# A change to a kernel

A Trainium2 kernel in Tile for eight cores. Each change is traced through the code before it is run; then its result is given, and at the end why.

## The inputs

From the reference program:

~~~python
kernel_name = 'mk_audio_tower_d1_tok_audfeat512_r4_a30714'
~~~

The reference program's inputs, by name, type and shape, before any split over the cores:

~~~text
x: bfloat16 [64, 375, 128]
L0_tok_W: bfloat16 [128, 2048]
L0_tok_b: bfloat16 [128]
L0_attn_w_qkv: bfloat16 [128, 384]
L0_attn_w_out: bfloat16 [128, 128]
L0_attn_b_out: bfloat16 [128]
L0_ffn_w1: bfloat16 [64, 128, 256]
L0_ffn_b1: bfloat16 [64, 256]
L0_ffn_w2: bfloat16 [64, 256, 128]
L0_ffn_b2: bfloat16 [64, 128]
L0_ffn_router_w: bfloat16 [128, 64]
L0_ffn_router_b: bfloat16 [64]
~~~

## The kernel

This version passes the check below.

~~~python
import numpy as np
import ml_dtypes
from concourse import mybir
BF = mybir.dt.bfloat16
F32 = mybir.dt.float32
AF = mybir.ActivationFunctionType
OP = mybir.AluOpType
AX = mybir.AxisListType
NP = 4
NT = 46
TOK = 368
E = 64
H = 256
D = 128
def input_shard_spec():
    return {"x": (("core_a", "core_b", "hbm"), None, None)}
def _consts():
    bf = ml_dtypes.bfloat16
    ident = np.eye(128, dtype=np.float32)
    kmask = np.zeros((128, 8, NT), np.float32)
    for h in range(8):
        kmask[16 * h:16 * h + 16, h, :] = 0.25
    vmask = np.zeros((128, 34), np.float32)
    vmask[0:46, 0:16] = 1.0
    vmask[46:92, 16:32] = 1.0
    vmask[0:46, 32] = 1.0
    vmask[46:92, 33] = 1.0
    allc = np.concatenate([ident, kmask.reshape(128, -1), vmask], axis=1)
    return allc.astype(bf)
def kernel(tc, ins, outs):
    nc = tc.nc
    x, out = ins["x"], outs[0]
    ctab = nc.inline_tensor(_consts(), name="ctab")
    NC_ = 128 + 8 * NT + 34
    with tc.sbuf_pool(name="big", bufs=1) as big, tc.sbuf_pool(name="wk", bufs=2) as wk:
        cst = big.tile([128, NC_], BF, name="cst")
        ident = cst[:, 0:128]
        kmask = cst[:, 128:128 + 8 * NT]
        vmask = cst[:, 128 + 8 * NT:NC_]
        X = big.tile([96, NP, 8, 128], BF, name="X")
        xT = [big.tile([128, 1032], BF, name=f"xT{j}") for j in range(NP)]
        xTv = [t[:, 0:1024].rearrange("d (r s m) -> d r s m", r=8, s=2) for t in xT]
        nc.vector.memset(X[64:96, 3, :, :], 0.0)
        for j in range(NP):
            nc.gpsimd.memset(xT[j][:, 0:1024].rearrange("d (a m) -> d a m", m=64)[:, :, 48:64], 0.0)
            nc.gpsimd.memset(xT[j][:, 1024:1032], 0.0)
        xf = x[:, :, :].flatten().rearrange("(r d) -> r d", d=128)
        def load_x(b, eng):
            j, s = divmod(b, 2)
            if b < 7:
                src = xf[375 * b:375 * b + 384, :].rearrange("(m r) d -> m r d", r=8)
                eng.dma_start(out=X[48 * s:48 * s + 48, j], in_=src)
            else:
                src = xf[375 * b:375 * b + 256, :].rearrange("(m r) d -> m r d", r=8)
                eng.dma_start(out=X[48:80, j], in_=src)
                src = xf[375 * b + 256:375 * b + 368, :].rearrange("(m r) d -> m r d", r=8)
                eng.dma_start(out=X[80:94, j], in_=src)
                src = xf[375 * b + 368:375 * b + 375, :].rearrange("(m r) d -> m r d", r=7)
                eng.dma_start(out=X[94:95, j, 0:7], in_=src)
        Wsb = big.tile([128, 2048], BF, name="Wsb")
        nc.scalar.dma_start(out=cst[:], in_=ctab[:, :])
        load_x(0, nc.sync)
        load_x(1, nc.scalar)
        for i in range(2):
            nc.sync.dma_start(out=Wsb[:, 1024 * i:1024 * i + 1024], in_=ins["L0_tok_W"][:, 1024 * i:1024 * i + 1024])
        for b in range(2, 8):
            load_x(b, nc.sync if b % 2 == 0 else nc.scalar)
        wqkv = big.tile([128, 384], BF, name="wqkv")
        nc.sync.dma_start(out=wqkv[:], in_=ins["L0_attn_w_qkv"][:, :])
        wout = big.tile([128, 128], BF, name="wout")
        nc.sync.dma_start(out=wout[:], in_=ins["L0_attn_w_out"][:, :])
        brow = big.tile([1, 2, 128], BF, name="brow")
        nc.sync.dma_start(out=brow[:, 0], in_=ins["L0_tok_b"][:].unsqueeze(0))
        nc.sync.dma_start(out=brow[:, 1], in_=ins["L0_attn_b_out"][:].unsqueeze(0))
        rw = big.tile([128, E], BF, name="rw")
        nc.sync.dma_start(out=rw[:], in_=ins["L0_ffn_router_w"][:, :])
        rbrow = big.tile([1, E], BF, name="rbrow")
        nc.sync.dma_start(out=rbrow[:], in_=ins["L0_ffn_router_b"][:].unsqueeze(0))
        b2sb = big.tile([E, D], BF, name="b2sb")
        nc.sync.dma_start(out=b2sb[:], in_=ins["L0_ffn_b2"][:, :])
        w1 = big.tile([128, E, H], BF, name="w1")
        w2 = big.tile([128, E, 2, D], BF, name="w2")
        w1d, w2d, b1d = ins["L0_ffn_w1"], ins["L0_ffn_w2"], ins["L0_ffn_b1"]
        nc.sync.dma_start(out=w1[127:128, :, :], in_=b1d[:, :].unsqueeze(0))
        lrows = []
        for k in range(8):
            lrow = wk.tile([1, 8, H], BF, name="lrow", bufs=3)
            nc.sync.dma_start(out=lrow[:], in_=w1d[8 * k:8 * k + 8, 127:128, :].rearrange("e d h -> d e h"))
            lrows.append(lrow)
            sl = slice(8 * k, 8 * k + 8)
            nc.sync.dma_start(out=w1[0:112, sl], in_=w1d[sl, 0:112, :].rearrange("e d h -> d e h"))
            nc.sync.dma_start(out=w1[112:127, sl], in_=w1d[sl, 112:127, :].rearrange("e d h -> d e h"))
            nc.sync.dma_start(out=w2[:, sl], in_=w2d[sl].rearrange("e (p c) d -> p e c d", c=2))
        ones = big.tile([1, 128], BF, name="ones")
        nc.vector.memset(ones[:], 1.0)
        nc.scalar.preload_act_table_set("natural_log_exp_and_others")
        Vbd = [big.tile([92, 2, 4, 34], BF, name=f"Vbd{j}") for j in range(NP)]
        for j in range(NP):
            nc.vector.tensor_copy(
                Vbd[j][:, :, :, 32:34].rearrange("p s g c -> p (s g) c"),
                vmask[0:92, 32:34].unsqueeze(1).to_broadcast([92, 8, 2]))
        x2 = [big.tile([128, 128], BF, name=f"x2_{j}") for j in range(NP)]
        for j in range(NP):
            nc.vector.memset(x2[j][:, 127:128], 1.0)
        rlast = big.tile([1, E], BF, name="rlast")
        nc.sync.dma_start(out=rlast[:], in_=ins["L0_ffn_router_w"][127:128, :])
        x2T = big.tile([128, NP, 2, NT], BF, name="x2T")
        h2 = [big.tile([128, 128], F32, name=f"h2_{j}") for j in range(NP)]
        lg = big.tile([128, NP, E], F32, name="lg")
        WT = big.tile([128, 16, 128], BF, name="WT")
        comb = big.tile([128, NP, E], BF, name="comb")
        combT = big.tile([E, NP, 2, NT], BF, name="combT")
        ysb = big.tile([128, NP, 2, 64], BF, name="ysb")
        nc.gpsimd.memset(ysb[:], 0.0)
        def rstd_of(mv, name):
            r = wk.tile([128, 1], F32, name=name + "l", bufs=4)
            nc.vector.tensor_scalar(r[:], mv[:, 1:2], 1e-5, None, op0=OP.add)
            r1 = wk.tile([128, 1], F32, name=name + "m", bufs=4)
            nc.scalar.activation(r1[:], r[:], AF.Ln)
            r2 = wk.tile([128, 1], F32, name=name + "e", bufs=4)
            nc.scalar.activation(r2[:], r1[:], AF.Exp, scale=-0.5)
            return r2
        with tc.psum_pool(name="ph", bufs=1) as ph, tc.psum_pool(name="pw", bufs=4) as pw:
            hps = [ph.tile([128, 128], F32, name=f"hps{j}") for j in range(NP)]
            pr = pw.tile([128, 512], F32, name="p", tag="p")
            nc.tensor.matmul(pr[:, 0:E], ones[:], rlast[:], start=True, stop=True)
            rwp = big.tile([128, E], BF, name="rwp")
            nc.vector.tensor_tensor(rwp[:], rw[:], pr[:, 0:E], op=OP.subtract)
            nc.sync.dma_start(out=rwp[127:128, :], in_=rbrow[:])
            def xpose_x(j):
                pt = pw.tile([128, 8, 96], BF, name="p", tag="p")
                for r in range(8):
                    nc.tensor.transpose(pt[:, r], X[:, j, r, :], ident[0:96, 0:96])
                pv = pt[:].rearrange("d r (s m) -> d r s m", s=2)
                nc.scalar.copy(xTv[j][:, 0:4, :, 0:48], pv[:, 0:4])
                nc.vector.tensor_copy(xTv[j][:, 4:8, :, 0:48], pv[:, 4:8])
                nc.vector.memset(xTv[j][:, 7, :, 46:47], 0.0)
            def xpose_w(i):
                pt = pw.tile([128, 4, 128], BF, name="p", tag="p")
                Wv = Wsb[:].rearrange("e (d p) -> e p d", p=16)
                for q in range(4):
                    nc.tensor.transpose(pt[:, q], Wv[:, 4 * i + q, :], ident[:, :])
                if i % 2 == 0:
                    nc.scalar.copy(WT[:, 4 * i:4 * i + 4], pt[:])
                else:
                    nc.vector.tensor_copy(WT[:, 4 * i:4 * i + 4], pt[:])
            xpose_x(0)
            for i in range(4):
                xpose_w(i)
            for j in range(1, NP):
                xpose_x(j)
            for j in range(NP):
                nc.tensor.matmul(hps[j][:], ones[:], brow[:, 0], start=True, stop=False)
                for p in range(16):
                    r, off = p % 8, p // 8
                    nc.tensor.matmul(hps[j][:], xT[j][:, 128 * r + off:128 * r + off + 128], WT[:, p], start=False, stop=(p == 15))
                st = wk.tile([128, 6], F32, name="st", bufs=4)
                nc.vector.bn_stats(st[:], hps[j][:])
                mv = wk.tile([128, 2], F32, name="mv", bufs=4)
                nc.vector.bn_aggr(mv[:], st[:])
                rs = rstd_of(mv, "a")
                hn = wk.tile([128, 128], BF, name="hn", bufs=4)
                nc.vector.tensor_scalar(hn[:], hps[j][:], mv[:, 0:1], rs[:], op0=OP.subtract, op1=OP.mult)
                pt = pw.tile([128, 128], BF, name="p", tag="p")
                nc.tensor.transpose(pt[:], hn[:], ident[:, :])
                hnT = wk.tile([128, 2, 64], BF, name="hnT", bufs=4)
                nc.scalar.copy(hnT[:].rearrange("p s n -> p (s n)"), pt[:])
                hnd = wk.tile([128, 2, 2, NT], BF, name="hnd", bufs=4)
                nc.vector.tensor_copy(
                    hnd[:], pt[:].rearrange("p (s n) -> p s n", s=2)[:, :, 0:NT].unsqueeze(2).to_broadcast([128, 2, 2, NT]))
                pq = pw.tile([128, 512], F32, name="p", tag="p")
                nc.tensor.matmul(pq[:, 0:128], wqkv[:, 0:128], hnT[:].rearrange("p s n -> p (s n)"), start=True, stop=True)
                nc.tensor.matmul(pq[:, 128:256], wqkv[:, 128:256], hnT[:].rearrange("p s n -> p (s n)"), start=True, stop=True)
                for s in range(2):
                    nc.tensor.matmul(pq[0:92, 256 + 128 * s:384 + 128 * s],
                                     hnd[:, s].rearrange("p a n -> p (a n)"),
                                     wqkv[:, 256:384], start=True, stop=True)
                qk = wk.tile([128, 256], BF, name="qk", bufs=4)
                nc.scalar.copy(qk[:], pq[:, 0:256])
                nc.vector.tensor_tensor(
                    Vbd[j][:, :, :, 0:32].rearrange("p s g c -> p (s g) c"),
                    pq[0:92, 256:512].rearrange("p (a c) -> p a c", c=32),
                    vmask[0:92, 0:32].unsqueeze(1).to_broadcast([92, 8, 32]), op=OP.mult)
                Kbd = wk.tile([128, 2, 8, NT], BF, name="Kbd", bufs=2)
                for s in range(2):
                    nc.vector.tensor_tensor(
                        Kbd[:, s],
                        qk[:, 128 + 64 * s:128 + 64 * s + NT].unsqueeze(1).to_broadcast([128, 8, NT]),
                        kmask.rearrange("p (h k) -> p h k", h=8), op=OP.mult)
                ps = pw.tile([128, 8, NT], F32, name="p", tag="p")
                for s in range(2):
                    nc.tensor.matmul(ps[64 * s:64 * s + 64].rearrange("p h k -> p (h k)"),
                                     qk[:, 64 * s:64 * s + 64], Kbd[:, s].rearrange("p h k -> p (h k)"),
                                     start=True, stop=True)
                mx = wk.tile([128, 8], F32, name="mx", bufs=4)
                nc.vector.tensor_reduce(mx[:], ps[:], op=OP.max, axis=AX.X)
                sx = wk.tile([128, 8, NT], F32, name="sx", bufs=2)
                nc.vector.tensor_tensor(sx[:], ps[:], mx[:].unsqueeze(2).to_broadcast([128, 8, NT]), op=OP.subtract)
                P = wk.tile([128, 8 * NT], BF, name="P", bufs=2)
                nc.scalar.activation(P[:], sx[:].rearrange("p h k -> p (h k)"), AF.Exp)
                pp = pw.tile([92, 4, 128], BF, name="p", tag="p")
                for g in range(4):
                    nc.tensor.transpose(pp[:, g], P[:, 92 * g:92 * g + 92], ident[:, :])
                PT = wk.tile([92, 4, 128], BF, name="PT", bufs=2)
                nc.scalar.copy(PT[:], pp[:])
                po = pw.tile([128, 4, 34], F32, name="p", tag="p")
                for s in range(2):
                    for g in range(4):
                        nc.tensor.matmul(po[64 * s:64 * s + 64, g], PT[:, g, 64 * s:64 * s + 64], Vbd[j][:, s, g],
                                         start=True, stop=True, skip_group_check=True)
                ri = wk.tile([128, 4, 2], F32, name="ri", bufs=4)
                nc.vector.reciprocal(ri[:], po[:, :, 32:34])
                on = wk.tile([128, 8, 16], BF, name="on", bufs=4)
                nc.vector.tensor_tensor(
                    on[:].rearrange("p (g a) c -> p g a c", g=4),
                    po[:, :, 0:32].rearrange("p g (a c) -> p g a c", a=2),
                    ri[:].unsqueeze(3).to_broadcast([128, 4, 2, 16]), op=OP.mult)
                pt = pw.tile([128, 128], BF, name="p", tag="p")
                nc.tensor.transpose(pt[:], on[:].rearrange("p h c -> p (h c)"), ident[:, :])
                oT = wk.tile([128, 128], BF, name="oT", bufs=4)
                nc.scalar.copy(oT[:], pt[:])
                nc.tensor.matmul(hps[j][:], ones[:], brow[:, 1], start=False, stop=False, skip_group_check=True)
                nc.tensor.matmul(hps[j][:], oT[:], wout[:], start=False, stop=True, skip_group_check=True)
                st = wk.tile([128, 6], F32, name="st2", bufs=4)
                nc.vector.bn_stats(st[:], hps[j][:])
                mv = wk.tile([128, 2], F32, name="mv2", bufs=4)
                nc.vector.bn_aggr(mv[:], st[:])
                rs = rstd_of(mv, "b")
                nc.vector.tensor_scalar(x2[j][:, 0:127], hps[j][:, 0:127], mv[:, 0:1], rs[:], op0=OP.subtract, op1=OP.mult)
                pt = pw.tile([128, 2, 64], BF, name="p", tag="p")
                nc.tensor.transpose(pt[:].rearrange("p s n -> p (s n)"), x2[j][:], ident[:, :])
                x2s = wk.tile([128, 128], BF, name="x2s", bufs=4)
                nc.scalar.copy(x2s[:], pt[:].rearrange("p s n -> p (s n)"))
                nc.vector.tensor_copy(x2T[:, j], pt[:, :, 0:NT])
                nc.scalar.copy(h2[j][:], hps[j][:])
                pl = pw.tile([128, E], F32, name="p", tag="p")
                nc.tensor.matmul(pl[:], x2s[:], rwp[:], start=True, stop=True)
                nc.vector.tensor_copy(lg[:, j], pl[:])
            lm = wk.tile([128, NP], F32, name="lm")
            nc.vector.tensor_reduce(lm[:], lg[:], op=OP.max, axis=AX.X)
            e1 = wk.tile([128, NP, E], F32, name="e1")
            nc.vector.tensor_tensor(e1[:], lg[:], lm[:].unsqueeze(2).to_broadcast([128, NP, E]), op=OP.subtract)
            nc.scalar.activation(e1[:], e1[:], AF.Exp)
            sm = wk.tile([128, NP], F32, name="sm")
            nc.vector.tensor_reduce(sm[:], e1[:], op=OP.add, axis=AX.X)
            rsm = wk.tile([128, NP], F32, name="rsm")
            nc.vector.reciprocal(rsm[:], sm[:])
            z = wk.tile([128, NP, E], F32, name="z")
            nc.vector.scalar_tensor_tensor(z[:], e1[:], -1.0, rsm[:].unsqueeze(2).to_broadcast([128, NP, E]), op0=OP.add, op1=OP.mult)
            nc.scalar.activation(z[:], z[:], AF.Exp)
            nl = wk.tile([128, NP, E], F32, name="nl")
            nc.vector.tensor_scalar(nl[:], lg[:], -1.0, None, op0=OP.mult)
            for j in range(NP):
                for rnd in range(3):
                    m8 = wk.tile([128, 8], F32, name="m8", bufs=4)
                    nc.vector.max(m8[:], nl[:, j])
                    if rnd == 2:
                        nc.vector.memset(m8[:, 6:8], 3.0e38)
                    nc.vector.match_replace(nl[:, j], m8[:], nl[:, j], -3.0e38)
            cw = wk.tile([128, NP, E], F32, name="cw")
            nc.vector.scalar_tensor_tensor(cw[:], nl[:], -1.0e38, z[:], op0=OP.is_gt, op1=OP.mult)
            cs = wk.tile([128, NP], F32, name="cs")
            nc.vector.tensor_reduce(cs[:], cw[:], op=OP.add, axis=AX.X)
            rcs = wk.tile([128, NP], F32, name="rcs")
            nc.vector.reciprocal(rcs[:], cs[:])
            nc.vector.tensor_tensor(comb[:], cw[:], rcs[:].unsqueeze(2).to_broadcast([128, NP, E]), op=OP.mult)
            pc = pw.tile([E, NP, 2, 64], BF, name="p", tag="p")
            for j in range(NP):
                nc.tensor.transpose(pc[:, j].rearrange("p s n -> p (s n)"), comb[:, j], ident[:, :])
            nc.vector.tensor_copy(combT[:].rearrange("p j s n -> p (j s) n"),
                                  pc[:, :, :, 0:NT].rearrange("p j s n -> p (j s) n"))
        with tc.psum_pool(name="py", bufs=1) as py, tc.psum_pool(name="pf", bufs=2) as pf:
            y = py.tile([128, TOK], F32, name="y")
            x2f = x2T[:].rearrange("p j s n -> p (j s n)")
            combf = combT[:].rearrange("p j s n -> p (j s n)")
            lbs = []
            for k in range(8):
                lb = wk.tile([128, 8, H], BF, name="lb", bufs=2)
                nc.gpsimd.partition_broadcast(lb[:].rearrange("p e h -> p (e h)"), lrows[k][:].rearrange("p e h -> p (e h)"))
                lbs.append(lb)
                for q in range(2):
                    sl = slice(8 * k + 4 * q, 8 * k + 4 * q + 4)
                    nc.vector.tensor_tensor(w1[0:127, sl], w1[0:127, sl], lb[0:127, 4 * q:4 * q + 4], op=OP.subtract)
            cbs = []
            for k in range(8):
                crow = wk.tile([1, 8, TOK], BF, name="crow", bufs=2)
                nc.sync.dma_start(out=crow[:], in_=combf[8 * k:8 * k + 8, :])
                cb = wk.tile([128, 8, TOK], BF, name="cb", bufs=4)
                nc.gpsimd.partition_broadcast(cb[:].rearrange("p e t -> p (e t)"), crow[:].rearrange("p e t -> p (e t)"))
                cbs.append(cb)
            nc.tensor.matmul(y[:], b2sb[:], combf, start=True, stop=False)
            for e in range(E):
                hh = pf.tile([128, 2, 512], F32, name="hh")
                for c in range(2):
                    nc.tensor.matmul(hh[:, c, 0:TOK], w1[:, e, :].rearrange("d (p c) -> d c p", c=2)[:, c], x2f,
                                     start=True, stop=True)
                g = wk.tile([128, 2, TOK], BF, name="g", bufs=6)
                nc.scalar.activation(g[:], hh[:, :, 0:TOK], AF.Gelu)
                g2 = wk.tile([128, 2, TOK], BF, name="g2", bufs=4)
                nc.vector.tensor_tensor(g2[:], g[:], cbs[e // 8][:, e % 8].unsqueeze(1).to_broadcast([128, 2, TOK]), op=OP.mult)
                for c in range(2):
                    nc.tensor.matmul(y[:], w2[:, e, c], g2[:, c], start=False, stop=(e == E - 1 and c == 1))
            nc.scalar.copy(ysb[:].rearrange("p j s n -> p (j s) n")[:, :, 0:NT], y[:].rearrange("p (a n) -> p a n", n=NT))
            po = pf.tile([128, NP, 128], BF, name="po")
            osb = big.tile([128, NP, 128], BF, name="osb")
            for j in range(NP):
                nc.tensor.transpose(po[:, j], ysb[:, j].rearrange("p s n -> p (s n)"), ident[:, :])
                nc.vector.tensor_tensor(osb[:, j], po[:, j], h2[j][:], op=OP.add)
        every = big.tile([128, 8, NP * 128], BF, name="every")
        with tc.collective(replica_groups=[list(range(8))], shared_outs=[every[:]], sems=1) as cc:
            (recv,) = cc.sems
            inc = cc.remote_dma_broadcast_einops(every[:], osb[:].rearrange("p j d -> p (j d)"), remote_sem=recv, repeat="R p f -> S p R f")
            cc.wait_inc(recv, inc, acquire=[every[:]])
        ov = out[:, :, :].rearrange("(r j s) n d -> s n r j d", r=8, j=NP) if len(out.shape) == 3 else \
            out[:, :].rearrange("(r j s n) d -> s n r j d", r=8, j=NP, s=2)
        for s in range(2):
            for r in range(8):
                (nc.sync if r % 2 else nc.scalar).dma_start(
                    out=ov[s, :, r], in_=every[64 * s:64 * s + NT, r].rearrange("n (j d) -> n j d", j=NP))
~~~

## The check

Each version is built for the chip and then run in the instruction-level simulator with its race detector on. The run must end, and the outputs must be finite and agree with the reference within bounds. A version can fail by a data race, a semaphore race, a deadlock, NaN or inf, wrong values, a read of memory that it has not written, or a refusal by the build. The simulator fills memory that was never written with NaN and refuses most reads of bytes that still belong to an earlier tile. Tile gives a tile its slot at its first write; tiles of one tag take their slots in the order in which the code first writes them, while other ready work may be reordered; a deadlock over slots is found when the kernel is built.

## Change 1, to the kernel above

~~~diff
--- before.py
+++ after.py
@@ -32,7 +32,9 @@
     x, out = ins["x"], outs[0]
     ctab = nc.inline_tensor(_consts(), name="ctab")
     NC_ = 128 + 8 * NT + 34
-    with tc.sbuf_pool(name="big", bufs=1) as big, tc.sbuf_pool(name="wk", bufs=2) as wk:
+    ET = mybir.EngineType
+    with tc.sbuf_pool(name="big", bufs=1) as big, tc.sbuf_pool(name="wk", bufs=2) as wk, \
+            tc.manual_schedule(engines={ET.PE, ET.Activation, ET.DVE, ET.Pool, ET.SP}):
         cst = big.tile([128, NC_], BF, name="cst")
         ident = cst[:, 0:128]
         kmask = cst[:, 128:128 + 8 * NT]
@@ -40,47 +42,43 @@
         X = big.tile([96, NP, 8, 128], BF, name="X")
         xT = [big.tile([128, 1032], BF, name=f"xT{j}") for j in range(NP)]
         xTv = [t[:, 0:1024].rearrange("d (r s m) -> d r s m", r=8, s=2) for t in xT]
-        nc.vector.memset(X[64:96, 3, :, :], 0.0)
-        for j in range(NP):
-            nc.gpsimd.memset(xT[j][:, 0:1024].rearrange("d (a m) -> d a m", m=64)[:, :, 48:64], 0.0)
-            nc.gpsimd.memset(xT[j][:, 1024:1032], 0.0)
         xf = x[:, :, :].flatten().rearrange("(r d) -> r d", d=128)
-        def load_x(b, eng):
-            j, s = divmod(b, 2)
-            if b < 7:
-                src = xf[375 * b:375 * b + 384, :].rearrange("(m r) d -> m r d", r=8)
-                eng.dma_start(out=X[48 * s:48 * s + 48, j], in_=src)
-            else:
-                src = xf[375 * b:375 * b + 256, :].rearrange("(m r) d -> m r d", r=8)
-                eng.dma_start(out=X[48:80, j], in_=src)
-                src = xf[375 * b + 256:375 * b + 368, :].rearrange("(m r) d -> m r d", r=8)
-                eng.dma_start(out=X[80:94, j], in_=src)
-                src = xf[375 * b + 368:375 * b + 375, :].rearrange("(m r) d -> m r d", r=7)
-                eng.dma_start(out=X[94:95, j, 0:7], in_=src)
         Wsb = big.tile([128, 2048], BF, name="Wsb")
-        nc.scalar.dma_start(out=cst[:], in_=ctab[:, :])
-        load_x(0, nc.sync)
-        load_x(1, nc.scalar)
-        for i in range(2):
-            nc.sync.dma_start(out=Wsb[:, 1024 * i:1024 * i + 1024], in_=ins["L0_tok_W"][:, 1024 * i:1024 * i + 1024])
-        for b in range(2, 8):
-            load_x(b, nc.sync if b % 2 == 0 else nc.scalar)
         wqkv = big.tile([128, 384], BF, name="wqkv")
-        nc.sync.dma_start(out=wqkv[:], in_=ins["L0_attn_w_qkv"][:, :])
         wout = big.tile([128, 128], BF, name="wout")
-        nc.sync.dma_start(out=wout[:], in_=ins["L0_attn_w_out"][:, :])
         brow = big.tile([1, 2, 128], BF, name="brow")
-        nc.sync.dma_start(out=brow[:, 0], in_=ins["L0_tok_b"][:].unsqueeze(0))
-        nc.sync.dma_start(out=brow[:, 1], in_=ins["L0_attn_b_out"][:].unsqueeze(0))
         rw = big.tile([128, E], BF, name="rw")
-        nc.sync.dma_start(out=rw[:], in_=ins["L0_ffn_router_w"][:, :])
         rbrow = big.tile([1, E], BF, name="rbrow")
-        nc.sync.dma_start(out=rbrow[:], in_=ins["L0_ffn_router_b"][:].unsqueeze(0))
+        rlast = big.tile([1, E], BF, name="rlast")
         b2sb = big.tile([E, D], BF, name="b2sb")
-        nc.sync.dma_start(out=b2sb[:], in_=ins["L0_ffn_b2"][:, :])
         w1 = big.tile([128, E, H], BF, name="w1")
         w2 = big.tile([128, E, 2, D], BF, name="w2")
         w1d, w2d, b1d = ins["L0_ffn_w1"], ins["L0_ffn_w2"], ins["L0_ffn_b1"]
+        def xrows(b, n):
+            return xf[375 * b:375 * b + n, :].rearrange("(m r) d -> m (r d)", r=8)
+        def load_x1(s, j):
+            nc.sync.dma_start(out=X[48 * s:48 * s + 48, j].rearrange("m r d -> m (r d)"), in_=xrows(2 * j + s, 384))
+        nc.vector.memset(X[64:96, 3, :, :], 0.0)
+        nc.scalar.dma_start(out=cst[:], in_=ctab[:, :])
+        nc.scalar.dma_start(out=Wsb[:, 0:1024], in_=ins["L0_tok_W"][:, 0:1024])
+        nc.scalar.dma_start(out=Wsb[:, 1024:2048], in_=ins["L0_tok_W"][:, 1024:2048])
+        for j in range(3):
+            load_x1(0, j)
+            load_x1(1, j)
+        load_x1(0, 3)
+        nc.sync.dma_start(out=X[48:80, 3].rearrange("m r d -> m (r d)"), in_=xrows(7, 256))
+        nc.sync.dma_start(out=X[80:94, 3].rearrange("m r d -> m (r d)"),
+                          in_=xf[2625 + 256:2625 + 368, :].rearrange("(m r) d -> m (r d)", r=8))
+        nc.sync.dma_start(out=X[94:95, 3, 0:7].rearrange("m r d -> m (r d)"),
+                          in_=xf[2625 + 368:3000, :].rearrange("(m r) d -> m (r d)", r=7))
+        nc.gpsimd.dma_start(out=brow[:, 0], in_=ins["L0_tok_b"][:].unsqueeze(0))
+        nc.gpsimd.dma_start(out=wqkv[:], in_=ins["L0_attn_w_qkv"][:, :])
+        nc.gpsimd.dma_start(out=brow[:, 1], in_=ins["L0_attn_b_out"][:].unsqueeze(0))
+        nc.gpsimd.dma_start(out=wout[:], in_=ins["L0_attn_w_out"][:, :])
+        nc.gpsimd.dma_start(out=rw[:], in_=ins["L0_ffn_router_w"][:, :])
+        nc.gpsimd.dma_start(out=rlast[:], in_=ins["L0_ffn_router_w"][127:128, :])
+        nc.gpsimd.dma_start(out=rbrow[:], in_=ins["L0_ffn_router_b"][:].unsqueeze(0))
+        nc.gpsimd.dma_start(out=b2sb[:], in_=ins["L0_ffn_b2"][:, :])
         nc.sync.dma_start(out=w1[127:128, :, :], in_=b1d[:, :].unsqueeze(0))
         lrows = []
         for k in range(8):
@@ -91,52 +89,50 @@
             nc.sync.dma_start(out=w1[0:112, sl], in_=w1d[sl, 0:112, :].rearrange("e d h -> d e h"))
             nc.sync.dma_start(out=w1[112:127, sl], in_=w1d[sl, 112:127, :].rearrange("e d h -> d e h"))
             nc.sync.dma_start(out=w2[:, sl], in_=w2d[sl].rearrange("e (p c) d -> p e c d", c=2))
+        nc.scalar.preload_act_table_set("natural_log_exp_and_others")
         ones = big.tile([1, 128], BF, name="ones")
         nc.vector.memset(ones[:], 1.0)
-        nc.scalar.preload_act_table_set("natural_log_exp_and_others")
-        Vbd = [big.tile([92, 2, 4, 34], BF, name=f"Vbd{j}") for j in range(NP)]
-        for j in range(NP):
-            nc.vector.tensor_copy(
-                Vbd[j][:, :, :, 32:34].rearrange("p s g c -> p (s g) c"),
-                vmask[0:92, 32:34].unsqueeze(1).to_broadcast([92, 8, 2]))
         x2 = [big.tile([128, 128], BF, name=f"x2_{j}") for j in range(NP)]
         for j in range(NP):
+            nc.vector.memset(xT[j][:, 0:1024].rearrange("d (a m) -> d a m", m=64)[:, :, 48:64], 0.0)
+            nc.vector.memset(xT[j][:, 1024:1032], 0.0)
             nc.vector.memset(x2[j][:, 127:128], 1.0)
-        rlast = big.tile([1, E], BF, name="rlast")
-        nc.sync.dma_start(out=rlast[:], in_=ins["L0_ffn_router_w"][127:128, :])
+        Vbd = [big.tile([92, 2, 4, 34], BF, name=f"Vbd{j}") for j in range(NP)]
+        rwp = big.tile([128, E], BF, name="rwp")
         x2T = big.tile([128, NP, 2, NT], BF, name="x2T")
         h2 = [big.tile([128, 128], F32, name=f"h2_{j}") for j in range(NP)]
-        lg = big.tile([128, NP, E], F32, name="lg")
         WT = big.tile([128, 16, 128], BF, name="WT")
-        comb = big.tile([128, NP, E], BF, name="comb")
         combT = big.tile([E, NP, 2, NT], BF, name="combT")
         ysb = big.tile([128, NP, 2, 64], BF, name="ysb")
-        nc.gpsimd.memset(ysb[:], 0.0)
-        def rstd_of(mv, name):
-            r = wk.tile([128, 1], F32, name=name + "l", bufs=4)
-            nc.vector.tensor_scalar(r[:], mv[:, 1:2], 1e-5, None, op0=OP.add)
-            r1 = wk.tile([128, 1], F32, name=name + "m", bufs=4)
-            nc.scalar.activation(r1[:], r[:], AF.Ln)
-            r2 = wk.tile([128, 1], F32, name=name + "e", bufs=4)
-            nc.scalar.activation(r2[:], r1[:], AF.Exp, scale=-0.5)
-            return r2
+        eps = big.tile([128, 1], F32, name="eps")
+        nc.vector.memset(eps[:], 1e-5)
+        lbs = {}
+        def lb_bcast(k):
+            lb = wk.tile([128, 8, H], BF, name="lb", bufs=3)
+            nc.gpsimd.partition_broadcast(lb[:].rearrange("p e h -> p (e h)"), lrows[k][:].rearrange("p e h -> p (e h)"))
+            lbs[k] = lb
+        def w1_sub(i):
+            sl = slice(4 * i, 4 * i + 4)
+            nc.vector.tensor_tensor(w1[0:127, sl], w1[0:127, sl], lbs[i // 2][0:127, 4 * (i % 2):4 * (i % 2) + 4], op=OP.subtract)
         with tc.psum_pool(name="ph", bufs=1) as ph, tc.psum_pool(name="pw", bufs=4) as pw:
             hps = [ph.tile([128, 128], F32, name=f"hps{j}") for j in range(NP)]
-            pr = pw.tile([128, 512], F32, name="p", tag="p")
-            nc.tensor.matmul(pr[:, 0:E], ones[:], rlast[:], start=True, stop=True)
-            rwp = big.tile([128, E], BF, name="rwp")
-            nc.vector.tensor_tensor(rwp[:], rw[:], pr[:, 0:E], op=OP.subtract)
-            nc.sync.dma_start(out=rwp[127:128, :], in_=rbrow[:])
-            def xpose_x(j):
-                pt = pw.tile([128, 8, 96], BF, name="p", tag="p")
-                for r in range(8):
-                    nc.tensor.transpose(pt[:, r], X[:, j, r, :], ident[0:96, 0:96])
-                pv = pt[:].rearrange("d r (s m) -> d r s m", s=2)
-                nc.scalar.copy(xTv[j][:, 0:4, :, 0:48], pv[:, 0:4])
-                nc.vector.tensor_copy(xTv[j][:, 4:8, :, 0:48], pv[:, 4:8])
-                nc.vector.memset(xTv[j][:, 7, :, 46:47], 0.0)
+            T = [dict() for _ in range(NP)]
+            def ptile(shape, dt=F32):
+                return pw.tile(shape, dt, name="p", tag="p")
+            def rstd_of(mv, nm):
+                r1 = wk.tile([128, 1], F32, name=nm + "m", bufs=4)
+                nc.scalar.activation(r1[:], mv[:, 1:2], AF.Ln, bias=eps[:])
+                r2 = wk.tile([128, 1], F32, name=nm + "e", bufs=4)
+                nc.scalar.activation(r2[:], r1[:], AF.Exp, scale=-0.5)
+                return r2
+            def stats(j, nm):
+                st = wk.tile([128, 6], F32, name=nm + "s", bufs=4)
+                nc.vector.bn_stats(st[:], hps[j][:])
+                mv = wk.tile([128, 2], F32, name=nm + "v", bufs=4)
+                nc.vector.bn_aggr(mv[:], st[:])
+                T[j]["mv"] = mv
             def xpose_w(i):
-                pt = pw.tile([128, 4, 128], BF, name="p", tag="p")
+                pt = ptile([128, 4, 128], BF)
                 Wv = Wsb[:].rearrange("e (d p) -> e p d", p=16)
                 for q in range(4):
                     nc.tensor.transpose(pt[:, q], Wv[:, 4 * i + q, :], ident[:, :])
@@ -144,33 +140,41 @@
                     nc.scalar.copy(WT[:, 4 * i:4 * i + 4], pt[:])
                 else:
                     nc.vector.tensor_copy(WT[:, 4 * i:4 * i + 4], pt[:])
-            xpose_x(0)
-            for i in range(4):
-                xpose_w(i)
-            for j in range(1, NP):
-                xpose_x(j)
-            for j in range(NP):
+            def s_x(j):
+                pt = ptile([128, 8, 96], BF)
+                for r in range(8):
+                    nc.tensor.transpose(pt[:, r], X[:, j, r, :], ident[0:96, 0:96])
+                pv = pt[:].rearrange("d r (s m) -> d r s m", s=2)
+                nc.scalar.copy(xTv[j][:, 0:4, :, 0:48], pv[:, 0:4])
+                nc.vector.tensor_copy(xTv[j][:, 4:8, :, 0:48], pv[:, 4:8])
+                nc.vector.memset(xTv[j][:, 7, :, 46:47], 0.0)
+            def s_patch(j):
                 nc.tensor.matmul(hps[j][:], ones[:], brow[:, 0], start=True, stop=False)
                 for p in range(16):
-                    r, off = p % 8, p // 8
-                    nc.tensor.matmul(hps[j][:], xT[j][:, 128 * r + off:128 * r + off + 128], WT[:, p], start=False, stop=(p == 15))
-                st = wk.tile([128, 6], F32, name="st", bufs=4)
-                nc.vector.bn_stats(st[:], hps[j][:])
-                mv = wk.tile([128, 2], F32, name="mv", bufs=4)
-                nc.vector.bn_aggr(mv[:], st[:])
-                rs = rstd_of(mv, "a")
+                    o = 128 * (p % 8) + p // 8
+                    nc.tensor.matmul(hps[j][:], xT[j][:, o:o + 128], WT[:, p], start=False, stop=(p == 15))
+            def s_ln1(j):
+                stats(j, "a")
+            def s_rs1(j):
+                T[j]["rs"] = rstd_of(T[j]["mv"], "a")
+            def s_hn(j):
                 hn = wk.tile([128, 128], BF, name="hn", bufs=4)
-                nc.vector.tensor_scalar(hn[:], hps[j][:], mv[:, 0:1], rs[:], op0=OP.subtract, op1=OP.mult)
-                pt = pw.tile([128, 128], BF, name="p", tag="p")
-                nc.tensor.transpose(pt[:], hn[:], ident[:, :])
-                hnT = wk.tile([128, 2, 64], BF, name="hnT", bufs=4)
-                nc.scalar.copy(hnT[:].rearrange("p s n -> p (s n)"), pt[:])
+                nc.vector.tensor_scalar(hn[:], hps[j][:], T[j]["mv"][:, 0:1], T[j]["rs"][:], op0=OP.subtract, op1=OP.mult)
+                T[j]["hn"] = hn
+            def s_hnT(j):
+                pt = ptile([128, 128], BF)
+                nc.tensor.transpose(pt[:], T[j]["hn"][:], ident[:, :])
+                hnT = wk.tile([128, 128], BF, name="hnT", bufs=4)
+                nc.scalar.copy(hnT[:], pt[:])
                 hnd = wk.tile([128, 2, 2, NT], BF, name="hnd", bufs=4)
                 nc.vector.tensor_copy(
                     hnd[:], pt[:].rearrange("p (s n) -> p s n", s=2)[:, :, 0:NT].unsqueeze(2).to_broadcast([128, 2, 2, NT]))
-                pq = pw.tile([128, 512], F32, name="p", tag="p")
-                nc.tensor.matmul(pq[:, 0:128], wqkv[:, 0:128], hnT[:].rearrange("p s n -> p (s n)"), start=True, stop=True)
-                nc.tensor.matmul(pq[:, 128:256], wqkv[:, 128:256], hnT[:].rearrange("p s n -> p (s n)"), start=True, stop=True)
+                T[j]["hnT"], T[j]["hnd"] = hnT, hnd
+            def s_qkv(j):
+                hnT, hnd = T[j]["hnT"], T[j]["hnd"]
+                pq = ptile([128, 512])
+                nc.tensor.matmul(pq[:, 0:128], wqkv[:, 0:128], hnT[:], start=True, stop=True)
+                nc.tensor.matmul(pq[:, 128:256], wqkv[:, 128:256], hnT[:], start=True, stop=True)
                 for s in range(2):
                     nc.tensor.matmul(pq[0:92, 256 + 128 * s:384 + 128 * s],
                                      hnd[:, s].rearrange("p a n -> p (a n)"),
@@ -181,13 +185,18 @@
                     Vbd[j][:, :, :, 0:32].rearrange("p s g c -> p (s g) c"),
                     pq[0:92, 256:512].rearrange("p (a c) -> p a c", c=32),
                     vmask[0:92, 0:32].unsqueeze(1).to_broadcast([92, 8, 32]), op=OP.mult)
+                T[j]["qk"] = qk
+            def s_kbd(j):
+                qk = T[j]["qk"]
                 Kbd = wk.tile([128, 2, 8, NT], BF, name="Kbd", bufs=2)
-                for s in range(2):
-                    nc.vector.tensor_tensor(
-                        Kbd[:, s],
-                        qk[:, 128 + 64 * s:128 + 64 * s + NT].unsqueeze(1).to_broadcast([128, 8, NT]),
-                        kmask.rearrange("p (h k) -> p h k", h=8), op=OP.mult)
-                ps = pw.tile([128, 8, NT], F32, name="p", tag="p")
+                nc.vector.tensor_tensor(
+                    Kbd[:],
+                    qk[:, 128:256].rearrange("p (s n) -> p s n", s=2)[:, :, 0:NT].unsqueeze(2).to_broadcast([128, 2, 8, NT]),
+                    kmask.rearrange("p (h k) -> p h k", h=8).unsqueeze(1).to_broadcast([128, 2, 8, NT]), op=OP.mult)
+                T[j]["Kbd"] = Kbd
+            def s_S(j):
+                qk, Kbd = T[j]["qk"], T[j]["Kbd"]
+                ps = ptile([128, 8, NT])
                 for s in range(2):
                     nc.tensor.matmul(ps[64 * s:64 * s + 64].rearrange("p h k -> p (h k)"),
                                      qk[:, 64 * s:64 * s + 64], Kbd[:, s].rearrange("p h k -> p (h k)"),
@@ -196,14 +205,21 @@
                 nc.vector.tensor_reduce(mx[:], ps[:], op=OP.max, axis=AX.X)
                 sx = wk.tile([128, 8, NT], F32, name="sx", bufs=2)
                 nc.vector.tensor_tensor(sx[:], ps[:], mx[:].unsqueeze(2).to_broadcast([128, 8, NT]), op=OP.subtract)
+                T[j]["sx"] = sx
+            def s_exp(j):
                 P = wk.tile([128, 8 * NT], BF, name="P", bufs=2)
-                nc.scalar.activation(P[:], sx[:].rearrange("p h k -> p (h k)"), AF.Exp)
-                pp = pw.tile([92, 4, 128], BF, name="p", tag="p")
+                nc.scalar.activation(P[:], T[j]["sx"][:].rearrange("p h k -> p (h k)"), AF.Exp)
+                T[j]["P"] = P
+            def s_PT(j):
+                pp = ptile([92, 4, 128], BF)
                 for g in range(4):
-                    nc.tensor.transpose(pp[:, g], P[:, 92 * g:92 * g + 92], ident[:, :])
+                    nc.tensor.transpose(pp[:, g], T[j]["P"][:, 92 * g:92 * g + 92], ident[:, :])
                 PT = wk.tile([92, 4, 128], BF, name="PT", bufs=2)
                 nc.scalar.copy(PT[:], pp[:])
-                po = pw.tile([128, 4, 34], F32, name="p", tag="p")
+                T[j]["PT"] = PT
+            def s_PV(j):
+                PT = T[j]["PT"]
+                po = ptile([128, 4, 34])
                 for s in range(2):
                     for g in range(4):
                         nc.tensor.matmul(po[64 * s:64 * s + 64, g], PT[:, g, 64 * s:64 * s + 64], Vbd[j][:, s, g],
@@ -215,105 +231,163 @@
                     on[:].rearrange("p (g a) c -> p g a c", g=4),
                     po[:, :, 0:32].rearrange("p g (a c) -> p g a c", a=2),
                     ri[:].unsqueeze(3).to_broadcast([128, 4, 2, 16]), op=OP.mult)
-                pt = pw.tile([128, 128], BF, name="p", tag="p")
-                nc.tensor.transpose(pt[:], on[:].rearrange("p h c -> p (h c)"), ident[:, :])
+                T[j]["on"] = on
+            def s_oT(j):
+                pt = ptile([128, 128], BF)
+                nc.tensor.transpose(pt[:], T[j]["on"][:].rearrange("p h c -> p (h c)"), ident[:, :])
                 oT = wk.tile([128, 128], BF, name="oT", bufs=4)
                 nc.scalar.copy(oT[:], pt[:])
+                T[j]["oT"] = oT
+            def s_out(j):
                 nc.tensor.matmul(hps[j][:], ones[:], brow[:, 1], start=False, stop=False, skip_group_check=True)
-                nc.tensor.matmul(hps[j][:], oT[:], wout[:], start=False, stop=True, skip_group_check=True)
-                st = wk.tile([128, 6], F32, name="st2", bufs=4)
-                nc.vector.bn_stats(st[:], hps[j][:])
-                mv = wk.tile([128, 2], F32, name="mv2", bufs=4)
-                nc.vector.bn_aggr(mv[:], st[:])
-                rs = rstd_of(mv, "b")
-                nc.vector.tensor_scalar(x2[j][:, 0:127], hps[j][:, 0:127], mv[:, 0:1], rs[:], op0=OP.subtract, op1=OP.mult)
-                pt = pw.tile([128, 2, 64], BF, name="p", tag="p")
+                nc.tensor.matmul(hps[j][:], T[j]["oT"][:], wout[:], start=False, stop=True, skip_group_check=True)
+            def s_ln2(j):
+                stats(j, "b")
+            def s_rs2(j):
+                T[j]["rs"] = rstd_of(T[j]["mv"], "b")
+            def s_x2(j):
+                nc.vector.tensor_scalar(x2[j][:, 0:127], hps[j][:, 0:127], T[j]["mv"][:, 0:1], T[j]["rs"][:], op0=OP.subtract, op1=OP.mult)
+            def s_x2T(j):
+                pt = ptile([128, 2, 64], BF)
                 nc.tensor.transpose(pt[:].rearrange("p s n -> p (s n)"), x2[j][:], ident[:, :])
                 x2s = wk.tile([128, 128], BF, name="x2s", bufs=4)
                 nc.scalar.copy(x2s[:], pt[:].rearrange("p s n -> p (s n)"))
                 nc.vector.tensor_copy(x2T[:, j], pt[:, :, 0:NT])
+                T[j]["x2s"] = x2s
+            def s_logit(j):
+                pl = ptile([128, E])
+                nc.tensor.matmul(pl[:], T[j]["x2s"][:], rwp[:], start=True, stop=True)
+                nm = wk.tile([128, 1], F32, name="nm", bufs=4)
+                nc.vector.tensor_reduce(nm[:], pl[:], op=OP.max, axis=AX.X, negate=True)
+                nl = wk.tile([128, E], F32, name="nl", bufs=4)
+                nc.vector.tensor_scalar(nl[:], pl[:], -1.0, None, op0=OP.mult)
+                T[j].update(nm=nm, nl=nl)
+            def s_e1(j):
+                e1 = wk.tile([128, E], F32, name="e1", bufs=4)
+                sm = wk.tile([128, 1], F32, name="sm", bufs=4)
+                nc.scalar.activation(e1[:], T[j]["nl"][:], AF.Exp, scale=-1.0, bias=T[j]["nm"][:], accum_out=sm[:])
+                T[j].update(e1=e1, sm=sm)
+            def s_r1(j):
+                r1 = wk.tile([128, 1], F32, name="r1", bufs=4)
+                nc.vector.reciprocal(r1[:], T[j]["sm"][:])
+                r2 = wk.tile([128, 1], F32, name="r2", bufs=4)
+                nc.vector.tensor_scalar(r2[:], r1[:], -1.0, None, op0=OP.mult)
+                T[j].update(r1=r1, r2=r2)
+            def s_e2(j):
+                z = wk.tile([128, E], F32, name="z", bufs=4)
+                nc.scalar.activation(z[:], T[j]["e1"][:], AF.Exp, scale=T[j]["r1"][:], bias=T[j]["r2"][:])
                 nc.scalar.copy(h2[j][:], hps[j][:])
-                pl = pw.tile([128, E], F32, name="p", tag="p")
-                nc.tensor.matmul(pl[:], x2s[:], rwp[:], start=True, stop=True)
-                nc.vector.tensor_copy(lg[:, j], pl[:])
-            lm = wk.tile([128, NP], F32, name="lm")
-            nc.vector.tensor_reduce(lm[:], lg[:], op=OP.max, axis=AX.X)
-            e1 = wk.tile([128, NP, E], F32, name="e1")
-            nc.vector.tensor_tensor(e1[:], lg[:], lm[:].unsqueeze(2).to_broadcast([128, NP, E]), op=OP.subtract)
-            nc.scalar.activation(e1[:], e1[:], AF.Exp)
-            sm = wk.tile([128, NP], F32, name="sm")
-            nc.vector.tensor_reduce(sm[:], e1[:], op=OP.add, axis=AX.X)
-            rsm = wk.tile([128, NP], F32, name="rsm")
-            nc.vector.reciprocal(rsm[:], sm[:])
-            z = wk.tile([128, NP, E], F32, name="z")
-            nc.vector.scalar_tensor_tensor(z[:], e1[:], -1.0, rsm[:].unsqueeze(2).to_broadcast([128, NP, E]), op0=OP.add, op1=OP.mult)
-            nc.scalar.activation(z[:], z[:], AF.Exp)
-            nl = wk.tile([128, NP, E], F32, name="nl")
-            nc.vector.tensor_scalar(nl[:], lg[:], -1.0, None, op0=OP.mult)
-            for j in range(NP):
+                T[j]["z"] = z
+            def s_top(j):
+                nl = T[j]["nl"]
                 for rnd in range(3):
                     m8 = wk.tile([128, 8], F32, name="m8", bufs=4)
-                    nc.vector.max(m8[:], nl[:, j])
+                    nc.vector.max(m8[:], nl[:])
                     if rnd == 2:
                         nc.vector.memset(m8[:, 6:8], 3.0e38)
-                    nc.vector.match_replace(nl[:, j], m8[:], nl[:, j], -3.0e38)
-            cw = wk.tile([128, NP, E], F32, name="cw")
-            nc.vector.scalar_tensor_tensor(cw[:], nl[:], -1.0e38, z[:], op0=OP.is_gt, op1=OP.mult)
-            cs = wk.tile([128, NP], F32, name="cs")
-            nc.vector.tensor_reduce(cs[:], cw[:], op=OP.add, axis=AX.X)
-            rcs = wk.tile([128, NP], F32, name="rcs")
-            nc.vector.reciprocal(rcs[:], cs[:])
-            nc.vector.tensor_tensor(comb[:], cw[:], rcs[:].unsqueeze(2).to_broadcast([128, NP, E]), op=OP.mult)
-            pc = pw.tile([E, NP, 2, 64], BF, name="p", tag="p")
+                    nc.vector.match_replace(nl[:], m8[:], nl[:], -3.0e38)
+            def s_comb(j):
+                cw = wk.tile([128, E], F32, name="cw", bufs=2)
+                cs = wk.tile([128, 1], F32, name="cs", bufs=4)
+                nc.vector.scalar_tensor_tensor(cw[:], T[j]["nl"][:], -1.0e38, T[j]["z"][:], op0=OP.is_gt, op1=OP.mult, accum_out=cs[:])
+                rc = wk.tile([128, 1], F32, name="rc", bufs=4)
+                nc.vector.reciprocal(rc[:], cs[:])
+                cmb = wk.tile([128, E], BF, name="cmb", bufs=4)
+                nc.vector.tensor_scalar(cmb[:], cw[:], rc[:], None, op0=OP.mult)
+                pc = ptile([E, 2, 64], BF)
+                nc.tensor.transpose(pc[:].rearrange("p s n -> p (s n)"), cmb[:], ident[:, :])
+                nc.vector.tensor_copy(combT[:, j], pc[:, :, 0:NT])
+            s_x(0)
+            xpose_w(0)
+            xpose_w(1)
+            s_x(1)
+            xpose_w(2)
+            xpose_w(3)
             for j in range(NP):
-                nc.tensor.transpose(pc[:, j].rearrange("p s n -> p (s n)"), comb[:, j], ident[:, :])
-            nc.vector.tensor_copy(combT[:].rearrange("p j s n -> p (j s) n"),
-                                  pc[:, :, :, 0:NT].rearrange("p j s n -> p (j s) n"))
-        with tc.psum_pool(name="py", bufs=1) as py, tc.psum_pool(name="pf", bufs=2) as pf:
+                nc.vector.tensor_copy(
+                    Vbd[j][:, :, :, 32:34].rearrange("p s g c -> p (s g) c"),
+                    vmask[0:92, 32:34].unsqueeze(1).to_broadcast([92, 8, 2]))
+            pr = ptile([128, E])
+            nc.tensor.matmul(pr[:], ones[:], rlast[:], start=True, stop=True)
+            nc.vector.tensor_tensor(rwp[:], rw[:], pr[:], op=OP.subtract)
+            nc.gpsimd.dma_start(out=rwp[127:128, :], in_=rbrow[:])
+            nc.gpsimd.memset(ysb[:], 0.0)
+            lb_bcast(0)
+            lb_bcast(1)
+            stages = [s_patch, s_ln1, s_rs1, s_hn, s_hnT, s_qkv, s_kbd, s_S, s_exp, s_PT, s_PV, s_oT, s_out,
+                      s_ln2, s_rs2, s_x2, s_x2T, s_logit, s_e1, s_r1, s_e2, s_top, s_comb]
+            SK = 2
+            order = sorted(((k + SK * j, j, k) for k in range(len(stages)) for j in range(NP)))
+            extra = {4: lambda: s_x(2), 6: lambda: s_x(3)}
+            s_x(2)
+            s_x(3)
+            done = set()
+            nsub = 0
+            for key, j, k in order:
+                stages[k](j)
+                if j == NP - 1 and k in (8, 13, 17):
+                    w1_sub(nsub)
+                    nsub += 1
+        x2f = x2T[:].rearrange("p j s n -> p (j s n)")
+        combf = combT[:].rearrange("p j s n -> p (j s n)")
+        every = big.tile([128, 8, NP * 128], BF, name="every")
+        NPE = 8
+        LAG = 3
+        with tc.psum_pool(name="py", bufs=1) as py, tc.psum_pool(name="pf", bufs=3) as pf:
             y = py.tile([128, TOK], F32, name="y")
-            x2f = x2T[:].rearrange("p j s n -> p (j s n)")
-            combf = combT[:].rearrange("p j s n -> p (j s n)")
-            lbs = []
-            for k in range(8):
-                lb = wk.tile([128, 8, H], BF, name="lb", bufs=2)
-                nc.gpsimd.partition_broadcast(lb[:].rearrange("p e h -> p (e h)"), lrows[k][:].rearrange("p e h -> p (e h)"))
-                lbs.append(lb)
-                for q in range(2):
-                    sl = slice(8 * k + 4 * q, 8 * k + 4 * q + 4)
-                    nc.vector.tensor_tensor(w1[0:127, sl], w1[0:127, sl], lb[0:127, 4 * q:4 * q + 4], op=OP.subtract)
-            cbs = []
-            for k in range(8):
+            G = {}
+            cbs = {}
+            def cb_bcast(k):
                 crow = wk.tile([1, 8, TOK], BF, name="crow", bufs=2)
                 nc.sync.dma_start(out=crow[:], in_=combf[8 * k:8 * k + 8, :])
-                cb = wk.tile([128, 8, TOK], BF, name="cb", bufs=4)
+                cb = wk.tile([128, 8, TOK], BF, name="cb", bufs=3)
                 nc.gpsimd.partition_broadcast(cb[:].rearrange("p e t -> p (e t)"), crow[:].rearrange("p e t -> p (e t)"))
-                cbs.append(cb)
+                cbs[k] = cb
             nc.tensor.matmul(y[:], b2sb[:], combf, start=True, stop=False)
-            for e in range(E):
-                hh = pf.tile([128, 2, 512], F32, name="hh")
-                for c in range(2):
-                    nc.tensor.matmul(hh[:, c, 0:TOK], w1[:, e, :].rearrange("d (p c) -> d c p", c=2)[:, c], x2f,
-                                     start=True, stop=True)
-                g = wk.tile([128, 2, TOK], BF, name="g", bufs=6)
-                nc.scalar.activation(g[:], hh[:, :, 0:TOK], AF.Gelu)
-                g2 = wk.tile([128, 2, TOK], BF, name="g2", bufs=4)
-                nc.vector.tensor_tensor(g2[:], g[:], cbs[e // 8][:, e % 8].unsqueeze(1).to_broadcast([128, 2, TOK]), op=OP.mult)
-                for c in range(2):
-                    nc.tensor.matmul(y[:], w2[:, e, c], g2[:, c], start=False, stop=(e == E - 1 and c == 1))
+            for i in range(E + LAG):
+                if i < E:
+                    e = i
+                    hh = pf.tile([128, 2, 512], F32, name="hh")
+                    for c in range(2):
+                        nc.tensor.matmul(hh[:, c, 0:TOK], w1[:, e, :].rearrange("d (p c) -> d c p", c=2)[:, c], x2f,
+                                         start=True, stop=True)
+                    g = wk.tile([128, 2, TOK], BF, name="g", bufs=6)
+                    nc.scalar.activation(g[:], hh[:, :, 0:TOK], AF.Gelu)
+                    G[e] = g
+                if i % 8 == 0 and i // 8 + 1 < 8:
+                    cb_bcast(i // 8 + 1)
+                if i % 8 == 4 and i // 8 + 2 < 8:
+                    lb_bcast(i // 8 + 2)
+                if i % 4 == 2 and nsub < 16:
+                    w1_sub(nsub)
+                    nsub += 1
+                if i >= LAG:
+                    e = i - LAG
+                    g = G.pop(e)
+                    g2 = wk.tile([128, 2, TOK], BF, name="g2", bufs=4)
+                    if e < NPE:
+                        cp = py.tile([128, TOK], F32, name="cp")
+                        nc.tensor.matmul(cp[:], ident[0:E, e:e + 1].to_broadcast([E, 128]), combf, start=True, stop=True)
+                        cbe = cp[:]
+                    else:
+                        cbe = cbs[e // 8][:, e % 8]
+                    nc.vector.tensor_tensor(g2[:], g[:], cbe.unsqueeze(1).to_broadcast([128, 2, TOK]), op=OP.mult)
+                    for c in range(2):
+                        nc.tensor.matmul(y[:], w2[:, e, c], g2[:, c], start=False, stop=(e == E - 1 and c == 1))
+            osb = big.tile([128, NP, 128], BF, name="osb")
+            po = pf.tile([128, NP, 128], BF, name="po", tag="hh")
             nc.scalar.copy(ysb[:].rearrange("p j s n -> p (j s) n")[:, :, 0:NT], y[:].rearrange("p (a n) -> p a n", n=NT))
-            po = pf.tile([128, NP, 128], BF, name="po")
-            osb = big.tile([128, NP, 128], BF, name="osb")
             for j in range(NP):
                 nc.tensor.transpose(po[:, j], ysb[:, j].rearrange("p s n -> p (s n)"), ident[:, :])
+            for j in range(NP):
                 nc.vector.tensor_tensor(osb[:, j], po[:, j], h2[j][:], op=OP.add)
-        every = big.tile([128, 8, NP * 128], BF, name="every")
         with tc.collective(replica_groups=[list(range(8))], shared_outs=[every[:]], sems=1) as cc:
             (recv,) = cc.sems
             inc = cc.remote_dma_broadcast_einops(every[:], osb[:].rearrange("p j d -> p (j d)"), remote_sem=recv, repeat="R p f -> S p R f")
             cc.wait_inc(recv, inc, acquire=[every[:]])
-        ov = out[:, :, :].rearrange("(r j s) n d -> s n r j d", r=8, j=NP) if len(out.shape) == 3 else \
-            out[:, :].rearrange("(r j s n) d -> s n r j d", r=8, j=NP, s=2)
+        ov = out[:, :, :].rearrange("(a s) n d -> s n a d", s=2) if len(out.shape) == 3 else \
+            out[:, :].rearrange("(a s n) d -> s n a d", s=2, n=NT)
+        ev = every[:].rearrange("p r (j d) -> p (r j) d", d=128)
         for s in range(2):
-            for r in range(8):
-                (nc.sync if r % 2 else nc.scalar).dma_start(
-                    out=ov[s, :, r], in_=every[64 * s:64 * s + NT, r].rearrange("n (j d) -> n j d", j=NP))
+            nc.sync.dma_start(out=ov[s, 0:32], in_=ev[64 * s:64 * s + 32])
+            nc.scalar.dma_start(out=ov[s, 32:NT], in_=ev[64 * s + 32:64 * s + NT])
~~~

### Trace

1. The diff in order, without judgement.
 - `tc.manual_schedule(engines={PE, Activation, DVE, Pool, SP})` now wraps the body.
 - Loads are regrouped: `X` on SP, `cst` and `Wsb` on ACT, small weights on Pool. The padding memsets of `xT` move to DVE.
 - The loop that loads `lrow`, `w1` and `w2` on `nc.sync` stays in place, with `bufs=3` for `lrow`.
 - `lb` goes to 3 slots and is issued by `lb_bcast(k)`. `w1_sub(i)` handles four experts.
 - The per-`j` chain becomes 23 stages, ordered by `k + 2*j`. Router softmax becomes per `j`.
 - PSUM pools become `py` (`y`, `cp`) and `pf` with 3 slots of `hh`; `po` joins tag `hh`.
 - `cb` goes to 3 slots, issued by `cb_bcast(k)` inside the expert loop. Experts 0 to 7 take their weights from a matmul into `cp`.
 - Output DMAs go from 16 to 4.

2. Padding and inputs. `X[64:96, 3]` is zeroed before loads of partitions 48:80, 80:94 and 94:95, as before. For `xT`, columns 48:64 of each 64 and 1024:1032 are zeroed on DVE; `s_x` writes 0:48. Patch p=15 reads from 128*7+1=897 to 1024, so column 1024 is read and is zeroed. `s_x` for j=0,1,2,3 all come before `s_patch`; the `extra` dict is unused. Every byte has a writer.

3. PSUM space. First phase: 4 `hps` banks plus 4 slots of `p`, 8 banks. Second: `y` and `cp` at 1472 bytes take one bank each; `hh` is 4096 bytes, two banks, times 3 is six. Total 8. `po` at 1024 bytes fits a slot of `hh`. It fits.

4. Does `cp` hold the right row? `ident[0:E, e:e+1].to_broadcast([E,128])` as the stationary operand gives, on every partition, the sum over k of ident[k,e]*comb[k,t], which is comb[e,t]. `g2` then has one PSUM tensor input (`cp`) and one from SBUF (`g`), within the limit of one tensor input from PSUM that the Trainium skill's PSUM page gives for VectorE. Closed.

5. Indices of the expert loop. `cb_bcast` runs at i=0,8,...,48 for k=1..7; the first use, e=8, is at i=11, of `cbs[1]`, made at i=0. The last, e=63 at i=66, uses `cbs[7]` from i=48. `cbs[0]` is never read. `w1_sub`: 0,1,2 in the prologue; then i=2 gives 3, i=6 gives 4 (`lbs[2]` from i=4), i=14 gives 6 (`lbs[3]` from i=12), i=50 gives 15. Experts 12+4m are corrected at i=2+4m, ahead of their matmul at i=12+4m. No key is missing and no subtraction is late.

6. Slots in the staged chain. `Kbd` has 2 slots: `Kbd(j)` is written at key 6+2j and read at key 7+2j; `Kbd(j+2)` is written at 10+2j. `sx` is read one stage after its write, and so are `P` and `PT`. Each `p` tile is produced and drained within its own stage. `T[j]["mv"]` is replaced by `s_ln2` only after `s_hn` has used it. Nothing blocks here.

7. Router arithmetic. `e1 = exp(-nl + nm)` with `nm` the negated max gives exp(l - max). `z = exp(e1*r1 - r1)` equals the former exp((e1-1)*rsm). `accum_out` supplies the sums. `combT[:, j]` receives the transposed weights. Values agree.

8. `lrow` under the new schedule. The unchanged loop issues, on SP, `lrow` 0 to 7, each followed by three weight DMAs. With `bufs=3`, the first write of lrow 3 needs lrow 0 released, and lrow 0 is read by `lb_bcast(0)`. Likewise lrow 4 needs `lb_bcast(1)`, lrow 5 needs `lb_bcast(2)`, lrow 6 needs `lb_bcast(3)`, lrow 7 needs `lb_bcast(4)`. Formerly, ready work on SP and Pool could be reordered, and all eight `lb` broadcasts were also written ahead of the first `cb`. Now SP and Pool are both named to the manual schedule, whose plain reading is that each engine keeps the written order.

9. Pool in written order: weight DMAs, the `rwp` row, `memset(ysb)`, `lb_bcast(0)`, `lb_bcast(1)`, then `cb_bcast(1)` at i=0, then `lb_bcast(2)` at i=4. Do the first two run? lrow 0 and 1 have free slots, so yes; that frees lrow 3 and lrow 4 on SP.

10. Next on SP is lrow 5, which waits for `lb_bcast(2)`. Next on Pool is the `partition_broadcast` of `cb_bcast(1)`, which reads `crow`. That `crow` is written by `nc.sync.dma_start(out=crow[:], in_=combf[8 * k:8 * k + 8, :])`, written on SP after lrow 5, 6, 7 and their weights. So:
 - SP at lrow 5 waits for Pool's `lb_bcast(2)`.
 - Pool at cb 1 waits for SP's `crow` for k=1, behind lrow 5.
 - `lb_bcast(2)` stands behind cb 1 on Pool.
 The circle closes.

11. Can another slot or engine break it? `lb` has a third slot free for k=2, so `lb` is not the obstacle; the Pool order is. `crow` has free slots; its DMA is only unreached. lrow 2 was loaded early, so `lb_bcast(2)` has its data but never its turn. With SP named to the manual schedule and kept in the written order, the SP wait for lrow 5 holds back `crow`. No line places a `crow` load on ACT or Pool.

12. Output. `(a s) n d` with a=(r j) matches `ev` over (r j); rows 0:32 and 32:46 cover 46. `every` and `osb` keep their layout. This closes.

13. Weighing. Values, indices and PSUM space close. The circle between lrow 5, `crow` 1 and `lb_bcast(2)` is met on any run that keeps written order on SP and Pool, and would be found while slots are assigned at build. The remaining doubt is only how strictly `manual_schedule` keeps that order. The forecast is a deadlock.

Verdict before the run: it deadlocks (chance of passing: 8 in 100).

### Result

The version deadlocked.

~~~text
concourse.bass_interp.DeadlockException: Deadlock detected!
Tile lrow_166 (needed by I-167, InstDMACopy from kernel.py::86) is waiting for a slot of tag 'lrow' (without tag= or offset=, a tile's tag is its name) of pool 'wk' (bufs=3); all of that tag's slots are held by lrow_151, lrow_156, lrow_161.
If the tiles on a line above must be live at the same time, raise bufs= for their tag or give some of them another tag.
Core 0, ins I-168, InstDMACopy from kernel.py::89 deadlocked waiting for instruction I-167, InstDMACopy from kernel.py::86 to start in instruction I-168
Core 0, ins I-169, InstDMACopy from kernel.py::90 deadlocked waiting for instruction I-168, InstDMACopy from kernel.py::89 to start in instruction I-169
Core 0, ins I-170, InstDMACopy from kernel.py::91 deadlocked waiting for instruction I-169, InstDMACopy from kernel.py::90 to start in instruction I-170
Core 0, ins I-172, InstDMACopy from kernel.py::86 deadlocked waiting for instruction I-167, InstDMACopy from kernel.py::86 to start in instruction I-172
Core 0, ins I-172, InstDMACopy from kernel.py::86 deadlocked waiting for instruction I-170, InstDMACopy from kernel.py::91 to start in instruction I-172
Core 0, ins I-173, InstDMACopy from kernel.py::89 deadlocked waiting for instruction I-172, InstDMACopy from kernel.py::86 to start in instruction I-173
Core 0, ins I-174, InstDMACopy from kernel.py::90 deadlocked waiting for instruction I-173, InstDMACopy from kernel.py::89 to start in instruction I-174
Core 0, ins I-175, InstDMACopy from kernel.py::91 deadlocked waiting for instruction I-174, InstDMACopy from kernel.py::90 to start in instruction I-175
Core 0, ins I-177, InstDMACopy from kernel.py::86 deadlocked waiting for instruction I-172, InstDMACopy from kernel.py::86 to start in instruction I-177
Core 0, ins I-177, InstDMACopy from kernel.py::86 deadlocked waiting for instruction I-175, InstDMACopy from kernel.py::91 
~~~

## Trying a fix

Steps 8 to 11 found it. The message numbers no lrow by k; by step 9 `lrow_166` for I-167 is likely lrow 5, and `lrow_151`, `lrow_156`, `lrow_161` likely lrow 2 to 4. I-168 to I-177 queue behind; the text is cut. `crow` needs another in-order queue; ACT has one.

~~~diff
--- before.py
+++ after.py
@@ -340,5 +340,5 @@
             def cb_bcast(k):
                 crow = wk.tile([1, 8, TOK], BF, name="crow", bufs=2)
-                nc.sync.dma_start(out=crow[:], in_=combf[8 * k:8 * k + 8, :])
+                nc.scalar.dma_start(out=crow[:], in_=combf[8 * k:8 * k + 8, :])
                 cb = wk.tile([128, 8, TOK], BF, name="cb", bufs=3)
                 nc.gpsimd.partition_broadcast(cb[:].rearrange("p e t -> p (e t)"), crow[:].rearrange("p e t -> p (e t)"))
~~~

On ACT the load of `crow` k follows only Gelu 8(k-1) and needs `combT` and the broadcast of cb k-2, so Pool reaches `lb_bcast(2)` and SP gets lrow 5. Later, lrow k waits for lb k-3, each issued before its need; cb k waits for cb k-3, last read at i=8k-14. Bytes and slots stay unchanged. The remaining risk is a fault that the deadlock hid, in the manual schedule, `cp` or the collective. Chance of passing: 85 in 100.

The patched version passed the check.

The pass confirms that taking the seven `crow` loads off SP is enough, with all five engines still in the manual schedule; the patched version was not run on a chip. It does not confirm the guessed lrow indices. The patch cures the fault and moves the waits of the `crow` loads from SP to ACT: a `crow` load waiting for a slot there would now hold later Gelus. Issuing `lb_bcast(2)`, `lb_bcast(3)` and `lb_bcast(4)` all ahead of `cb_bcast(1)` is another place, untested; `lb_bcast(2)` alone would not do, since on SP `crow` 1 also stands behind lrow 6 and 7.

## Why change 1 failed

The rule comes from the code and the message: two engines held to written order cannot each wait on the other's later instruction. The kernel before the change named no manual engine, and wrote all eight `lb` broadcasts before the first `crow`. With `crow` on `nc.scalar`, its load no longer stands behind a waiting lrow, which removes the cycle and silences no check.

On a chip. The build stops while the instructions are being ordered, so no program exists and nothing reaches a chip.

The trace in hindsight. Steps 8 to 11 decided it, and they hold. Recounted: 23 stages, 8 PSUM banks in each phase, `lb_bcast(2)` at i=4, `cb_bcast(1)` at i=0, last use of `cbs[7]` at i=66. Steps 8 and 13 rested on the plain reading of `manual_schedule`, whose strictness no printed line states; the deadlock, and the pass of the patched version with `ET.SP` still in the set, bear that reading out. Step 13's expectation that slot assignment would find it fits the message. The exact index of lrow_166 remains unprinted.

To carry over. When a change holds two engines to written order, walk both streams together through each rotating tag: a load waiting for a slot must not stand ahead of a load that the slot's releasing engine needs first.
